# A change to a kernel

A Trainium2 kernel in raw Bass. Each change is traced through the code before it is run; then its result is given, and at the end why.

## The inputs

From the reference program:

~~~python
kernel_name = 'mk_seq_postln_d1_jaxref_r8_c61703'
_drawn_inputs = setup_inputs
def setup_inputs(seed: int=0):
    np.random.seed(seed)
    _w = jnp.asarray
    def _L0_attn_setup():
        import jax, jax.numpy as jnp
        import numpy as np
        D_MODEL = 256
        N_HEADS = 16
        HEAD_DIM = D_MODEL // N_HEADS
        ROPE_THETA = 10000.0
        BATCH = 2
        SEQ_LEN = 256
        def _apply_rope(x):
            S = x.shape[2]
            inv_freq = 1.0 / ROPE_THETA ** (jnp.arange(0, HEAD_DIM, 2, dtype=jnp.float32) / HEAD_DIM)
            t = jnp.arange(S, dtype=jnp.float32)
            freqs = jnp.outer(t, inv_freq)
            cos = jnp.cos(freqs)
            sin = jnp.sin(freqs)
            x1 = x[..., 0::2]
            x2 = x[..., 1::2]
            rot = jnp.stack([x1 * cos - x2 * sin, x1 * sin + x2 * cos], axis=-1)
            return rot.reshape(x.shape)
        key = jax.random.key(seed)
        ks = jax.random.split(key, 5)
        scale = 1.0 / np.sqrt(D_MODEL)
        x = jax.random.normal(ks[0], (BATCH, SEQ_LEN, D_MODEL), dtype=jnp.float32)
        Wq = jax.random.normal(ks[1], (D_MODEL, D_MODEL), dtype=jnp.float32) * scale
        Wk = jax.random.normal(ks[2], (D_MODEL, D_MODEL), dtype=jnp.float32) * scale
        Wv = jax.random.normal(ks[3], (D_MODEL, D_MODEL), dtype=jnp.float32) * scale
        Wo = jax.random.normal(ks[4], (D_MODEL, D_MODEL), dtype=jnp.float32) * scale
        return {'x': x, 'Wq': Wq, 'Wk': Wk, 'Wv': Wv, 'Wo': Wo}
    _L0_attn_in = _L0_attn_setup()
    def _L0_ffn_setup():
        import jax, jax.numpy as jnp
        import numpy as np
        def _sparsify_2to4(h):
            B, S, I = h.shape
            g = h.reshape(B, S, I // 4, 4)
            a = jnp.abs(g)
            _, idx = jax.lax.top_k(a, 2)
            pos = jnp.arange(4)
            mask = (pos == idx[..., 0:1]) | (pos == idx[..., 1:2])
            return (g * mask.astype(g.dtype)).reshape(B, S, I)
        key = jax.random.key(seed)
        k1, k2, k3, k4 = jax.random.split(key, 4)
        B, S, H, I = (4, 256, 256, 1024)
        x = jax.random.normal(k1, (B, S, H), dtype=jnp.float32)
        w_gate = jax.random.normal(k2, (H, I), dtype=jnp.float32) / np.sqrt(H)
        w_up = jax.random.normal(k3, (H, I), dtype=jnp.float32) / np.sqrt(H)
        w_down = jax.random.normal(k4, (I, H), dtype=jnp.float32) / np.sqrt(I)
        return {'x': x, 'w_gate': w_gate, 'w_up': w_up, 'w_down': w_down}
    _L0_ffn_in = _L0_ffn_setup()
    _d = {'L0_attn_x': _L0_attn_in['x'], 'L0_attn_Wq': _L0_attn_in['Wq'], 'L0_attn_Wk': _L0_attn_in['Wk'], 'L0_attn_Wv': _L0_attn_in['Wv'], 'L0_attn_Wo': _L0_attn_in['Wo'], 'L0_ffn_w_gate': _L0_ffn_in['w_gate'], 'L0_ffn_w_up': _L0_ffn_in['w_up'], 'L0_ffn_w_down': _L0_ffn_in['w_down']}
    _x0 = _d['L0_attn_x']
    _d['L0_attn_x'] = jax.random.normal(jax.random.fold_in(jax.random.key(seed), 1), (8, 512, 256), dtype=_x0.dtype)
    del _x0
    return _d
def setup_inputs(seed=0):
    import zlib
    import numpy as np
    out = dict(_drawn_inputs(seed))
    spreads = {}
    factors = {}
    for name, (base, spread) in spreads.items():
        noise = np.random.default_rng([zlib.crc32(name.encode()), seed]).standard_normal(out[name].shape)
        drawn = base * np.exp(spread * noise) if base else spread * noise
        out[name] = jnp.asarray(drawn.astype(out[name].dtype))
    for name, factor in factors.items():
        out[name] = (out[name] * factor).astype(out[name].dtype)
    return out
~~~

## The kernel

This version passes the check below. Parts that the changes do not touch are left out, as marked.

~~~python
from contextlib import ExitStack
import concourse.bass as bass
from concourse import mybir
f32 = mybir.dt.float32
f32r = mybir.dt.float32r
bf16 = mybir.dt.bfloat16
ALU = mybir.AluOpType
ACT = mybir.ActivationFunctionType
AX = mybir.AxisListType
P = 128
B, S, D = 8, 512, 256
H, DH = 16, 16
I = 1024
NT = S // P
NC = D // P
HH = H // 2
EPS = 1e-5
NEG = -1e30
G4 = 4
NG = H // G4
ROWS = 64
ROWS_MAX = 3 * DH
ROWS_EXP = 3 * DH + 2
SLOTS = 20
STEPS = 20
FILLS = 20
Q3, Q02, Q1 = range(3)
FILL_KIND = [(0, Q3), (0, Q02), (1, Q3), (1, Q02), (0, Q1)]
FILL_AT = -25
WTILE = [0, 2, 1, 3]
WIN = 3
FIRST = {Q3: 9, Q02: 2, Q1: 6}
MISC = [
# ... lines 34 to 37 left out
T_PART = [0, 2, 1, 3]
V_FIRST, V_LAST = 0, 3
PV_FIRST_AT, PV_REST_AT = 3, 6
ROPE_AT = [-49, -49, -48, -47, -47, -46, -45, -45, -44, -44, -43, -43]
SPLIT_AT = [-54, -53]
QUARTER_AT = [-32, -30, -25, -20]
ROPE_2_AT = [-4, -4, -4, -2, -2, -1, 0, 1, 2, 3, 4, 5]
QUARTER_2 = [-31, -31, -25, -20]
PROLOGUE = (
# ... lines 47 to 54 left out
LN_AT = [47, 48]
G_FROM, G_TO = -5, SLOTS * (B - 1) + 51
WARM_FROM, WARM, WARM_END = SLOTS * (B - 1), 2, 24
def slot_of(op, b, i):
    if (op, b, i) in PROLOGUE or (b == 0 and op == "T"):
        return None
    at = next(at for o, n, at in MISC if (o, n) == (op, i))
    if b == 2:
        at = AT_2.get((op, i), at)
    return SLOTS * b + at
def batch_at(g, at):
    b, r = divmod(g - at, SLOTS)
    return b if r == 0 and 0 <= b < B else None
def batches_of(g, op, i, later=0):
    return [b for b in range(B) if slot_of(op, b, i) == g - later]
def misc_at(g):
    return [(op, b, i) for op, i, _ in MISC for b in batches_of(g, op, i)]
def bank_uses():
    order = [x for x in PROLOGUE if x[0] != "F"] + [x for g in range(G_FROM, G_TO) for x in misc_at(g)]
    return {x: (n % 3, n // 3 + 1) for n, x in enumerate(order)}
USES = bank_uses()
def wait_apart(engine, spare, semaphore, value):
    engine.wait_ge(semaphore, value)
    if not isinstance(value, int):
        engine.sem_inc(spare, 1)
class Shared:
    def __init__(self, nc, ctx):
        def sb(name, shape, dt=f32):
            return ctx.enter_context(nc.sbuf_tensor(name, shape, dt))
        def stack(pair):
            flat = pair[:].rearrange("p l c k q -> p (l c k q)")
            return flat.rearrange("p (hh n) -> p hh n", n=S)
# ... lines 87 to 91 left out
        self.y_sb = sb("y_sb", [P, NT, D])
        self.x1_out = ctx.enter_context(nc.semaphore("x1_out"))
# ... lines 94 to 96 left out
        self.weights_in = ctx.enter_context(nc.semaphore("ffn_weights_in"))
        self.xr_in = ctx.enter_context(nc.semaphore("xr_in"))
        self.w_parts = ctx.enter_context(nc.semaphore("w_parts"))
    def xr(self):
        return self.xh0[:].rearrange("p c n -> p (c n)").rearrange("p (t d) -> p t d", d=D).bitcast(f32)
    def halves(self):
        return [self.v_sb0[:].rearrange("p t h c -> p t (h c)"), self.qk_rot[:]]
    def raw_weights(self):
        gate, up = [h.rearrange("p (c n) m -> p c (n m)", c=NC) for h in self.halves()]
        down = [t[:].rearrange("p a n -> p (a n)") for t in (self.xT_sb, self.qk_raw)]
        return [gate, up, *down]
def attention_phase(nc, x, xT, wqkvT, woT, cos, sin, ffn_weights, q_parts, k_parts, x1, shared):
    ctx = ExitStack()
    with ctx:
        def sb(name, shape, dt=f32):
            return ctx.enter_context(nc.sbuf_tensor(name, shape, dt))
        def sem(name):
            return ctx.enter_context(nc.semaphore(name))
# ... lines 115 to 123 left out
        mhalf = sb("mhalf", [P, NT])
# ... lines 125 to 149 left out
        y_sb = shared.y_sb
        stats = sb("stats", [P, NT, 6])
        meanvar = sb("meanvar", [P, NT, 2])
        vare = sb("vare", [P, NT])
        rstd = sb("rstd", [P, NT])
        mrstd = sb("mrstd", [P, NT])
        mx_ps = ctx.enter_context(nc.psum_tensor("mx_ps", [P, 2, S], f32))
        ex_ps = ctx.enter_context(nc.psum_tensor("ex_ps", [P, 2, S], f32))
        pv_ps = ctx.enter_context(nc.psum_tensor("pv_ps", [P, S], f32))
        mi_ps = [ctx.enter_context(nc.psum_tensor(f"mi_ps{i}", [P, S], f32)) for i in range(3)]
# ... lines 160 to 162 left out
        const_s = sem("const_s")
# ... lines 164 to 192 left out
        stat = sem("stat")
        mv = sem("mv")
        rs = sem("rs")
        ln = sem("ln")
        x1_out = shared.x1_out
        PER_SPILL, PER_STACK, PER_NM = 4 * 16, 8 * 16, 4 * 16
        PV_PER, MASKS, LN_PER = 2 * NG, 4 * NG, 4
        def bank_of(op, b, i):
            return mi_ps[USES[op, b, i][0]]
        def wait_made(engine, op, b, i):
            bank, use = USES[op, b, i]
            engine.wait_ge(mi_full[bank], use)
        def made(op, b, i):
            return mi_full[USES[op, b, i][0]]
        def wait_evacuated(engine, op, b, i):
            bank, use = USES[op, b, i]
            engine.wait_ge(mi_ev[bank], use)
        def evacuated(op, b, i):
            return mi_ev[USES[op, b, i][0]]
        fourfold = [prob0[:].rearrange("p g n -> p (g n)"), prob13[:].rearrange("p g n -> p (g n)"),
                    oT_sb[0][:].rearrange("p g n -> p (g n)"), v_sb[1][:].rearrange("p t h c -> p (t h c)")]
        def rotated(b):
            return oT_sb[1] if b == 1 else qk_rot
        def fill_banks(b, f):
            return ex_ps if b == 0 and f % 2 else mx_ps
# ... lines 218 to 260 left out
            def load_xT(b):
                sp.wait_ge(x_split, 2 * b)
                sp.dma_start(xT_sb[:], xT[b].rearrange("(c p) n -> p c n", p=P)).then_inc(xT_in, 16)
# ... lines 264 to 295 left out
            def load_x(b):
                if b > 0:
                    sp.wait_ge(x1_out, 16 * b)
                sp.dma_start(y_sb[:], x[b].rearrange("(t p) d -> p t d", p=P)).then_inc(x_in, 16)
            def store_x1(b):
                sp.wait_ge(ln, NT * (b + 1))
                sp.dma_start(x1[b].rearrange("(t p) d -> p t d", p=P), y_sb[:]).then_inc(x1_out, 16)
            def load_ffn_weights():
                sp.wait_ge(pv_done, PV_PER * (B - 1))
                for dst, src in zip(shared.raw_weights(), ffn_weights):
                    sp.dma_start(dst, src).then_inc(shared.weights_in, 16)
                sp.wait_ge(x1_out, 16)
                sp.dma_start(shared.xr(), x1[0].rearrange("(t p) d -> p t d", p=P)).then_inc(shared.xr_in, 16)
# ... lines 309 to 352 left out
            def split_high(b):
                pool.wait_ge(xT_in, 16 * (b + 1))
                if b >= 2:
                    wait_made(pool, "V", b - 2, V_LAST)
                nc.gpsimd.tensor_scalar(xh[b % 2][:], xT_sb[:], 1.0, None, ALU.mult).then_inc(x_split, 1)
            def split_low(b):
                pool.wait_ge(x_split, 2 * b + 1)
                nc.gpsimd.tensor_tensor(xl[b % 2][:], xT_sb[:], xh[b % 2][:].bitcast(f32),
                                        ALU.subtract).then_inc(x_split, 1)
            def keep_causal(block, n):
                nc.gpsimd.affine_select(out=block, in_=block, compare_op=ALU.is_ge, fill=0.0, base=0,
                                        pattern=[[0, n], [1, P]], channel_multiplier=-1).then_inc(masked, 1)
# ... lines 365 to 375 left out
            def layer_norm(b):
                pool.wait_ge(mv, NT * (b + 1))
                if b > 0:
                    pool.wait_ge(ln, NT * b)
                nc.gpsimd.tensor_scalar(vare[:], meanvar[:, :, 1], EPS, None, ALU.add).then_inc(rs, 1)
                pool.wait_ge(rs, LN_PER * b + 1)
                nc.gpsimd.tensor_tensor(rstd[:], vare[:], mhalf[:], ALU.pow).then_inc(rs, 1)
                pool.wait_ge(rs, LN_PER * b + 2)
                nc.gpsimd.tensor_tensor(mrstd[:], meanvar[:, :, 0], rstd[:], ALU.mult).then_inc(rs, 1)
                pool.wait_ge(rs, LN_PER * b + 3)
                nc.gpsimd.tensor_scalar(mrstd[:], mrstd[:], -1.0, None, ALU.mult).then_inc(rs, 1)
# ... lines 387 to 416 left out
            def ev_qk(b, t):
                wait_made(act, "QK", b, t)
                if NT * b + t >= 2:
                    act.wait_ge(rope, 3 * (NT * b + t - 2) + 2)
                nc.scalar.activation(qk_raw[:, t % 2, :], bank_of("QK", b, t)[:], ACT.Copy).then_inc(
                    evacuated("QK", b, t), 1)
# ... lines 423 to 446 left out
            def high_replica(i):
                wait_made(act, "R", 0, i)
                if i >= 4:
                    wait_evacuated(act, "R", 0, i - 4)
                nc.scalar.activation(part_h[:, i % 4, :], bank_of("R", 0, i)[:], ACT.Copy).then_inc(rep_h, 1)
# ... lines 452 to 465 left out
            def ev_nm(b):
                wait_made(act, "nm", b, 0)
                if b > 0:
                    act.wait_ge(nm_dma, PER_NM * b)
                nc.scalar.activation(nmaxT_h[:], bank_of("nm", b, 0)[0:H, :], ACT.Copy).then_inc(nm_h, 1)
            def high_aT(b, c):
                wait_made(act, "aT", b, c)
                if b > 0:
                    wait_made(act, "Wo", b - 1, 1)
                nc.scalar.activation(aT_h[:, c, :], bank_of("aT", b, c)[:], ACT.Copy).then_inc(aT_hs, 1)
# ... lines 476 to 484 left out
            def ev_oT(b, j):
                act.wait_ge(pv_done, PV_PER * b + 2 * j + 2)
                if j == 0 and b > 1:
                    for t in range(NT):
                        wait_made(act, "O", b - 2, t)
                nc.scalar.activation(oT_sb[b % 2][:, j, :], pv_ps[:], ACT.Copy).then_inc(oT_ev, 1)
            def apply_norm(b, u):
                act.wait_ge(rs, LN_PER * (b + 1))
                for t in (2 * u, 2 * u + 1):
                    nc.scalar.activation(y_sb[:, t, :], y_sb[:, t, :], ACT.Identity, bias=mrstd[:, t:t + 1],
                                         scale=rstd[:, t:t + 1]).then_inc(ln, 1)
# ... lines 496 to 606 left out
            def low_aT(b, c):
                dve.wait_ge(aT_hs, NC * b + c + 1)
                nc.vector.tensor_tensor(aT_l[:, c, :], bank_of("aT", b, c)[:], aT_h[:, c, :].bitcast(f32),
                                        ALU.subtract).then_inc(evacuated("aT", b, c), 1)
            def residual(b, u):
                wait_made(dve, "Wo", b, u)
                dve.wait_ge(x_in, 16 * (b + 1))
                y = y_sb[:, 2 * u:2 * u + 2, :]
                nc.vector.tensor_tensor(y, bank_of("Wo", b, u)[:].rearrange("p (t d) -> p t d", t=2), y,
                                        ALU.add).then_inc(evacuated("Wo", b, u), 1)
            def statistics(b, u):
                wait_evacuated(dve, "Wo", b, u)
                if b > 0:
                    dve.wait_ge(mv, NT * b)
                for t in (2 * u, 2 * u + 1):
                    nc.vector.bn_stats(stats[:, t, :], y_sb[:, t, :]).then_inc(stat, 1)
            def mean_and_variance(b):
                for t in range(NT):
                    dve.wait_ge(stat, NT * b + t + 1)
                    if b > 0:
                        dve.wait_ge(rs, LN_PER * b)
                    nc.vector.bn_aggr(meanvar[:, t, :], stats[:, t, :]).then_inc(mv, 1)
# ... lines 629 to 682 left out
            def start_bank(op, b, i):
                bank, use = USES[op, b, i]
                if use > 1:
                    pe.wait_ge(mi_ev[bank], use - 1)
                return mi_ps[bank]
            def three_terms(out, lh, ll, rh, rl):
                terms = [(a, r, c) for c in range(NC) for a, r in ((lh, rh), (lh, rl), (ll, rh))]
                for n, (a, r, c) in enumerate(terms):
                    last = nc.tensor.matmul(out, a(c), r(c), start=n == 0, stop=n == len(terms) - 1)
                return last
# ... lines 693 to 821 left out
            def pv_product(b, j, kt, probs):
                for g in range(G4):
                    last = nc.tensor.matmul(pv_ps[32 * g:32 * g + 32, P * kt:], v_sb[b % 2][:, kt, G4 * j + g, :],
                                            probs(g), start=kt == 0, stop=kt == 2, skip_group_check=True)
                return last
# ... lines 827 to 834 left out
            def pv_rest(b, j):
                pe.wait_ge(masked, MASKS * b + 4 * j + 4)
                pv_product(b, j, 1, lambda g: prob13[:, g, 0:3 * P])
                pv_product(b, j, 3, lambda g: prob13[:, g, 3 * P:])
                pv_product(b, j, 2, lambda g: prob2[:, 2 * (g % 2) + g // 2, :]).then_inc(pv_done, 1)
            def stay_warm(n):
                pe.wait_ge(mx_read, FILLS * B)
                for _ in range(n):
                    nc.tensor.matmul(mx_ps[:, 0, :], wqkv_h[:, 0, 0:P], wqkv_h[:, 0, 0:S], start=True, stop=True)
# ... lines 844 to 883 left out
            stay_warm(WARM_END)
NK = I // P
HALVES = NK // 4
CMP = 10
HIGHS = 2 * HALVES
LN_STEPS = 4
DOWN_AFTER = {5: (0,), 6: (1,), 7: (2, 3)}
XT_AFTER = {1: 0, 5: 1}
def ffn_phase(nc, x1, out, shared):
    ctx = ExitStack()
    with ctx:
        def sb(name, shape, dt=f32):
            return ctx.enter_context(nc.sbuf_tensor(name, shape, dt))
        def sem(name):
            return ctx.enter_context(nc.semaphore(name))
        def ps(name, shape):
            return ctx.enter_context(nc.psum_tensor(name, shape, f32))
        wg_h, wg_l, wu_h, wu_l = [pair[:, part] for pair in (shared.gate, shared.up) for part in range(2)]
        wd_h, wd_l = [sb(n, [P, NK, D], f32r) for n in ("wd_h", "wd_l")]
        ident = shared.ident
        mhalf = sb("mhalf2", [P, NT])
        xr = shared.xr()
        xh = [sb(f"x1h{i}", [P, NC, S], f32r) for i in range(2)]
        xl = [sb(f"x1l{i}", [P, NC, S], f32r) for i in range(2)]
        h = shared.halves()
        g_sb = shared.qk_raw
        y_sb = [shared.xT_sb[:].rearrange("p c (t d) -> p (c t) d", d=D), shared.y_sb[:]]
        mag = sb("mag", [P, 4, S])
        ext = sb("ext", [P, 4, S])
        win = sb("win", [P, 2, 2, S], bf16)
        lim = sb("lim", [P, 4, S], bf16)
        hm_h = [sb(f"hm_h{i}", [P, NK, S], f32r) for i in range(2)]
        hm_l = [sb(f"hm_l{i}", [P, NK, S], f32r) for i in range(2)]
        stats = sb("stats2", [P, NT, 6])
        vare = sb("vare2", [P, NT])
        meanvar = [sb(f"meanvar2_{i}", [P, NT, 2]) for i in range(2)]
        rstd = [sb(f"rstd2_{i}", [P, NT]) for i in range(2)]
        mrstd = [sb(f"mrstd{i}", [P, NT]) for i in range(2)]
        g_ps = [ps(f"g_ps{i}", [P, S]) for i in range(2)]
        u_ps = [ps(f"u_ps{i}", [P, S]) for i in range(2)]
        d_ps = [ps(f"d_ps{i}", [P, S]) for i in range(2)]
        x_ps = ps("x_ps", [P, S])
        w_high = sem("f_w_high")
        w_low = sem("f_w_low")
        const_s = sem("f_const")
        xr_in = shared.xr_in
        y_in = sem("y_in")
        xt_done = sem("xt_done")
# ... lines 932 to 936 left out
        h_s = sem("h_s")
        mag_s = sem("mag_s")
        cmp_s = sem("cmp_s")
        hm_hs = sem("hm_hs")
        hm_ls = [sem(f"hm_ls{a}") for a in range(HALVES)]
        d_done = sem("d_done")
        res = sem("f_res")
        stat = sem("f_stat")
        mv = sem("f_mv")
        rs = sem("f_rs")
        ln = sem("f_ln")
        y_out = sem("y_out")
        spare_pool, spare_dve, spare_sp = sem("f_spare_pool"), sem("f_spare_dve"), sem("f_spare_sp")
        def down_bank(b, t):
            if isinstance(b, int) and b == B - 1:
                return (d_ps[0], d_ps[1], g_ps[0], g_ps[1])[t][:]
            return d_ps[t % 2][:]
        def x_bank(b, c):
            return (d_ps[0] if isinstance(b, int) and b == 0 and c == 1 else x_ps)[:]
        block = ctx.enter_context(nc.Block())
        @block.sync
        def _(sp):
            def load_xr(b):
                sp.wait_ge(xt_done, NC * b)
                sp.dma_start(xr, x1[b].rearrange("(t p) d -> p t d", p=P)).then_inc(xr_in, 16)
            def load_y(b, par):
                sp.dma_start(y_sb[par], x1[b].rearrange("(t p) d -> p t d", p=P)).then_inc(y_in, 16)
            def iteration(b, par, X=True, Dn=True):
                if Dn and not (isinstance(b, int) and b == B - 1):
                    sp.wait_ge(y_in, 16 * (b + 1))
                    load_y(b + 1, 1 - par)
                if X:
                    load_xr(b + 3)
                if Dn:
                    sp.wait_ge(ln, NT * (b + 1))
                    sp.dma_start(out[b].rearrange("(t p) d -> p t d", p=P), y_sb[par]).then_inc(y_out, 16)
                    wait_apart(sp, spare_sp, y_out, 16 * (b + 1))
            load_xr(1)
            sp.wait_ge(shared.x1_out, 16 * B)
            sp.wait_ge(w_low, 2)
            load_y(0, 0)
            iteration(-1, 1, Dn=False)
            with sp.Fori(0, 2) as i:
                iteration(2 * i, 0)
                iteration(2 * i + 1, 1)
            iteration(4, 0)
            for b in range(5, B):
                iteration(b, b % 2, X=False)
        @block.gpsimd
        def _(pool):
            nc.gpsimd.memset(mhalf[:], -0.5).then_inc(const_s, 1)
            pool.wait_ge(const_s, 1)
            def low_hm(b, par):
                pool.wait_ge(hm_hs, HIGHS * b + 2)
                nc.gpsimd.tensor_tensor(hm_l[par][:, 0:4, :], h[0][:], hm_h[par][:, 0:4, :].bitcast(f32),
                                        ALU.subtract).then_inc(hm_ls[0], 1)
            def layer_norm(b, par):
                wait_apart(pool, spare_pool, mv, NT * (b + 1))
                nc.gpsimd.tensor_scalar(vare[:], meanvar[par][:, :, 1], EPS, None, ALU.add).then_inc(rs, 1)
                pool.wait_ge(rs, LN_STEPS * b + 1)
                nc.gpsimd.tensor_tensor(rstd[par][:], vare[:], mhalf[:], ALU.pow).then_inc(rs, 1)
                pool.wait_ge(rs, LN_STEPS * b + 2)
                nc.gpsimd.tensor_tensor(mrstd[par][:], meanvar[par][:, :, 0], rstd[par][:], ALU.mult).then_inc(rs, 1)
                wait_apart(pool, spare_pool, rs, LN_STEPS * b + 3)
                nc.gpsimd.tensor_scalar(mrstd[par][:], mrstd[par][:], -1.0, None, ALU.mult).then_inc(rs, 1)
            low_hm(0, 0)
            with pool.Fori(0, 3) as i:
                low_hm(2 * i + 1, 1)
                layer_norm(2 * i, 0)
                low_hm(2 * i + 2, 0)
                layer_norm(2 * i + 1, 1)
            low_hm(7, 1)
            layer_norm(6, 0)
            layer_norm(7, 1)
        @block.scalar
        def _(act):
            raw = shared.raw_weights()
            def high_down(a):
                nc.scalar.activation(wd_h[:, 4 * a:4 * a + 4, :].rearrange("p k d -> p (k d)"), raw[2 + a],
                                     ACT.Copy).then_inc(w_high, 1)
            def high_x(b, c, par):
                act.wait_ge(xt_done, NC * b + c + 1)
                nc.scalar.activation(xh[par][:, c, :], x_bank(b, c), ACT.Copy).then_inc(xt_h, 1)
            def silu(b, k):
                act.wait_ge(g_done, NK * b + k + 1)
                if not (isinstance(b, int) and b == 0 and k < 2):
                    act.wait_ge(h_s, NK * b + k - 1)
                nc.scalar.activation(g_sb[:, k % 2, :], g_ps[k % 2][:], ACT.Silu).then_inc(silu_s, 1)
            def magnitude(b, a):
                act.wait_ge(h_s, NK * b + 4 * a + 4)
                if not (isinstance(b, int) and b == 0 and a == 0):
                    act.wait_ge(cmp_s, CMP * (HALVES * b + a - 1) + 3)
                nc.scalar.activation(mag[:], h[a][:], ACT.Abs).then_inc(mag_s, 1)
            def high_hm(b, a, par):
                for r in range(2):
                    act.wait_ge(cmp_s, CMP * (HALVES * b + a) + 9 + r)
                    nc.scalar.activation(hm_h[par][:, 4 * a + 2 * r:4 * a + 2 * r + 2, :], h[a][:, 2 * r:2 * r + 2, :],
                                         ACT.Copy).then_inc(hm_hs, 1)
            def apply_norm(b, par):
                act.wait_ge(rs, LN_STEPS * (b + 1))
                for t in range(NT):
                    nc.scalar.activation(y_sb[par][:, t, :], y_sb[par][:, t, :], ACT.Identity, bias=mrstd[par][:, t:t + 1],
                                         scale=rstd[par][:, t:t + 1]).then_inc(ln, 1)
            def iteration(b, par, G=True, X=True, Dn=True, norm=True):
                if G:
                    for k in range(NK):
                        silu(b + 1, k)
                        if norm and k == 2:
                            apply_norm(b - 1, 1 - par)
                        if X and k in XT_AFTER:
                            high_x(b + 2, XT_AFTER[k], par)
                        if k == 3 and Dn:
                            high_hm(b, 1, par)
                        if k == 4:
                            magnitude(b + 1, 0)
                        if k == 7:
                            high_hm(b + 1, 0, 1 - par)
                            magnitude(b + 1, 1)
                else:
                    high_hm(b, 1, par)
                    apply_norm(b - 1, 1 - par)
            for c in range(NC):
                high_x(0, c, 0)
            for a in range(HALVES):
                high_down(a)
            act.wait_ge(w_low, 2)
            iteration(-1, 1, Dn=False, norm=False)
            iteration(0, 0, norm=False)
            with act.Fori(0, 2) as i:
                iteration(2 * i + 1, 1)
                iteration(2 * i + 2, 0)
            iteration(5, 1)
            iteration(6, 0, X=False)
            iteration(7, 1, G=False, X=False)
            apply_norm(7, 1)
        @block.vector
        def _(dve):
            raw = shared.raw_weights()
            def low_down(a):
                dve.wait_ge(w_high, 1 + a)
                nc.vector.tensor_tensor(wd_l[:, 4 * a:4 * a + 4, :].rearrange("p k d -> p (k d)"), raw[2 + a],
                                        wd_h[:, 4 * a:4 * a + 4, :].rearrange("p k d -> p (k d)").bitcast(f32),
                                        ALU.subtract).then_inc(w_low, 1)
            def low_x(b, c, par):
                dve.wait_ge(xt_h, NC * b + c + 1)
                nc.vector.tensor_tensor(xl[par][:, c, :], x_bank(b, c), xh[par][:, c, :].bitcast(f32),
                                        ALU.subtract).then_inc(xt_l, 1)
            def product(b, k):
                dve.wait_ge(silu_s, NK * b + k + 1)
                dve.wait_ge(u_done, NK * b + k + 1)
                if k % 4 == 0 and not (isinstance(b, int) and b == 0):
                    dve.wait_ge(hm_ls[k // 4], (1 + k // 4) * b)
                nc.vector.tensor_tensor(h[k // 4][:, k % 4, :], u_ps[k % 2][:], g_sb[:, k % 2, :],
                                        ALU.mult).then_inc(h_s, 1)
            def compare(b, a, q):
                base = CMP * (HALVES * b + a)
                m = mag[:].rearrange("p (r e) n -> p r e n", r=2)
                if q == 0:
                    dve.wait_ge(mag_s, HALVES * b + a + 1)
                    if not (isinstance(b, int) and b == 0 and a == 0):
                        dve.wait_ge(cmp_s, base)
                    nc.vector.tensor_tensor(ext[:, 1:3, :], m[:, :, 0], m[:, :, 1], ALU.max).then_inc(cmp_s, 1)
                    nc.vector.tensor_tensor(ext[:, 0:4:3, :], m[:, :, 0], m[:, :, 1], ALU.min).then_inc(cmp_s, 1)
                elif q == 1:
                    nc.vector.tensor_tensor(win[:, :, 0], m[:, :, 0], m[:, :, 1], ALU.is_ge).then_inc(cmp_s, 1)
                    dve.wait_ge(cmp_s, base + 3)
                    nc.vector.tensor_scalar(win[:, :, 1], win[:, :, 0], -1.0, 1.0, ALU.mult,
                                            ALU.add).then_inc(cmp_s, 1)
                    nc.vector.tensor_tensor(lim[:, 0:2, :], ext[:, 0:2, :], ext[:, 2:4, :],
                                            ALU.is_ge).then_inc(cmp_s, 1)
                    dve.wait_ge(cmp_s, base + 5)
                    nc.vector.tensor_scalar(lim[:, 2:4, :], lim[:, 0:2, :], -1.0, 1.0, ALU.mult,
                                            ALU.add).then_inc(cmp_s, 1)
                elif q == 2:
                    dve.wait_ge(cmp_s, base + 6)
                    nc.vector.tensor_tensor(win[:], win[:], lim[:, 1:3, None, :].broadcast_to([P, 2, 2, S]),
                                            ALU.min).then_inc(cmp_s, 1)
                    dve.wait_ge(cmp_s, base + 7)
                    nc.vector.tensor_tensor(win[:], win[:], lim[:, 0:4:3, None, :].broadcast_to([P, 2, 2, S]),
                                            ALU.max).then_inc(cmp_s, 1)
                else:
                    dve.wait_ge(cmp_s, base + 8)
                    for r in range(2):
                        nc.vector.tensor_tensor(h[a][:, 2 * r:2 * r + 2, :], h[a][:, 2 * r:2 * r + 2, :],
                                                win[:, r], ALU.mult).then_inc(cmp_s, 1)
            def low_hm(b, par):
                for r in range(2):
                    k = 4 + 2 * r
                    dve.wait_ge(hm_hs, HIGHS * b + 3 + r)
                    nc.vector.tensor_tensor(hm_l[par][:, k:k + 2, :], h[1][:, 2 * r:2 * r + 2, :],
                                            hm_h[par][:, k:k + 2, :].bitcast(f32), ALU.subtract).then_inc(hm_ls[1], 1)
            def residual(b, t, par):
                dve.wait_ge(d_done, NT * b + t + 1)
                if t == 0:
                    dve.wait_ge(y_in, 16 * (b + 1))
                nc.vector.tensor_tensor(y_sb[par][:, t, :], down_bank(b, t)[:, 0:D], y_sb[par][:, t, :], ALU.add).then_inc(res, 1)
            def statistics(b, t, par):
                dve.wait_ge(res, NT * b + t + 1)
                nc.vector.bn_stats(stats[:, t, :], y_sb[par][:, t, :]).then_inc(stat, 1)
            def residual_and_statistics(b, t, par):
                residual(b, t, par)
                if t:
                    statistics(b, t - 1, par)
                if t == NT - 1:
                    statistics(b, t, par)
                    for n in range(NT):
                        wait_apart(dve, spare_dve, stat, NT * b + n + 1)
                        nc.vector.bn_aggr(meanvar[par][:, n, :], stats[:, n, :]).then_inc(mv, 1)
            def iteration(b, par, G=True, X=True, Dn=True):
                if G:
                    for k in range(NK):
                        if k == 4 and Dn:
                            low_hm(b, par)
                        product(b + 1, k)
                        if X and k in XT_AFTER:
                            low_x(b + 2, XT_AFTER[k], par)
                        if k < 3 and Dn:
                            compare(b, 1, k + 1)
                        if k >= 4:
                            compare(b + 1, 0, k - 4)
                        if Dn and k in DOWN_AFTER:
                            for t in DOWN_AFTER[k]:
                                residual_and_statistics(b, t, par)
                    compare(b + 1, 1, 0)
                else:
                    for q in range(1, 4):
                        compare(b, 1, q)
                    low_hm(b, par)
                    for t in range(NT):
                        residual_and_statistics(b, t, par)
            for c in range(NC):
                low_x(0, c, 0)
            for a in range(HALVES):
                low_down(a)
# ... lines 1171 to 1177 left out
        def _(pe):
            def project(b, k, par):
# ... lines 1180 to 1182 left out
                for dst, wh, wl, read, inc in ((g_ps, wg_h, wg_l, silu_s, g_done), (u_ps, wu_h, wu_l, h_s, u_done)):
                    if not first:
                        pe.wait_ge(read, NK * b + k - 1)
                    n = 0
                    for c in range(NC):
# ... lines 1188 to 1190 left out
                            n += 1
                    last.then_inc(inc, 1)
            def down_last(b, par):
                def terms(tiles, pairs, first=False, last=False):
                    for t in range(NT):
                        tok = slice(P * t, P * t + P)
                        todo = [(hm, w, k) for k in tiles for hm, w in pairs]
                        for n, (hm, w, k) in enumerate(todo):
                            product = nc.tensor.matmul(down_bank(b, t)[:, 0:D], hm[par][:, k, tok], w[:, k, :],
                                                       start=first and n == 0, stop=last and n == len(todo) - 1)
                        if last:
                            product.then_inc(d_done, 1)
                high = ((hm_h, wd_h), (hm_h, wd_l))
                low = ((hm_l, wd_h),)
                pe.wait_ge(res, NT * b)
                pe.wait_ge(hm_ls[0], b + 1)
                terms(range(4), high + low, first=True)
                for r in range(2):
                    pe.wait_ge(hm_hs, HIGHS * b + 3 + r)
                    terms(range(4 + 2 * r, 6 + 2 * r), high)
                pe.wait_ge(hm_ls[1], 2 * (b + 1))
                terms(range(4, NK), low, last=True)
            def down(b, t, par):
                if t == 0:
                    for a in range(HALVES):
                        pe.wait_ge(hm_ls[a], (1 + a) * (b + 1))
                if t >= 2:
                    pe.wait_ge(res, NT * b + t - 1)
                tok = slice(P * t, P * t + P)
                n = 0
                for k in range(NK):
                    for hm, w in ((hm_h, wd_h), (hm_h, wd_l), (hm_l, wd_h)):
                        last = nc.tensor.matmul(d_ps[t % 2][:, 0:D], hm[par][:, k, tok], w[:, k, :],
                                                start=n == 0, stop=n == 3 * NK - 1)
                        n += 1
                last.then_inc(d_done, 1)
# ... lines 1227 to 1234 left out
            def iteration(b, par, G=True, X=True, Dn=True):
                if G:
                    for k in range(NK):
                        project(b + 1, k, 1 - par)
                        if X and k in XT_AFTER:
                            transpose_x(b + 2, XT_AFTER[k])
                        if Dn and k in DOWN_AFTER:
                            for t in DOWN_AFTER[k]:
                                down(b, t, par)
                else:
                    down_last(b, par)
# ... lines 1246 to 1254 left out
def build(nc, x, xT, wqkvT, woT, wg, wu, wd, cos, sin, out):
    q_parts = nc.dram_tensor("q_parts", (2, H, 2 * DH, S), f32, kind="Internal").ap()
    k_parts = nc.dram_tensor("k_parts", (2, H, 2 * DH, S), f32, kind="Internal").ap()
    x1 = nc.dram_tensor("x1", (B, S, D), f32, kind="Internal").ap()
# ... lines 1259 to 1265 left out
def kernel(**inputs):
# ... lines 1267 to 1286 left out
    args = [nc.dram_tensor(n, v.shape, mybir.dt.from_np(v.dtype), kind="ExternalInput").ap()
            for n, v in arrays.items()]
    out = nc.dram_tensor("out", (B, S, D), f32, kind="ExternalOutput").ap()
# ... lines 1290 to 1293 left out
~~~

## The check

Each version is built for the chip and then run in the instruction-level simulator with its race detector on. The run must end, and the outputs must be finite and agree with the reference within bounds. A version can fail by a data race, a semaphore race, a deadlock, NaN or inf, wrong values, a read of memory that it has not written, or a refusal by the build. The simulator fills memory that was never written with NaN and refuses most reads of bytes that still belong to an earlier tile.

## Change 1, to the kernel above

~~~diff
--- before.py
+++ after.py
@@ -884,9 +884,10 @@
             stay_warm(WARM_END)
 NK = I // P
 HALVES = NK // 4
-CMP = 10
+CMP = 12
 HIGHS = 2 * HALVES
-LN_STEPS = 4
+LN_STEPS = 2
+LAST_CMP = 11
 DOWN_AFTER = {5: (0,), 6: (1,), 7: (2, 3)}
 XT_AFTER = {1: 0, 5: 1}
 def ffn_phase(nc, x1, out, shared):
@@ -901,21 +902,17 @@
         wg_h, wg_l, wu_h, wu_l = [pair[:, part] for pair in (shared.gate, shared.up) for part in range(2)]
         wd_h, wd_l = [sb(n, [P, NK, D], f32r) for n in ("wd_h", "wd_l")]
         ident = shared.ident
-        mhalf = sb("mhalf2", [P, NT])
         xr = shared.xr()
         xh = [sb(f"x1h{i}", [P, NC, S], f32r) for i in range(2)]
         xl = [sb(f"x1l{i}", [P, NC, S], f32r) for i in range(2)]
         h = shared.halves()
         g_sb = shared.qk_raw
         y_sb = [shared.xT_sb[:].rearrange("p c (t d) -> p (c t) d", d=D), shared.y_sb[:]]
-        mag = sb("mag", [P, 4, S])
-        ext = sb("ext", [P, 4, S])
-        win = sb("win", [P, 2, 2, S], bf16)
-        lim = sb("lim", [P, 4, S], bf16)
+        mag = [sb(f"mag{a}", [P, 4, S]) for a in range(HALVES)]
+        c_x, c_yz, c_st = [sb(n, [P, 4, S], bf16) for n in ("c_x", "c_yz", "c_st")]
         hm_h = [sb(f"hm_h{i}", [P, NK, S], f32r) for i in range(2)]
         hm_l = [sb(f"hm_l{i}", [P, NK, S], f32r) for i in range(2)]
         stats = sb("stats2", [P, NT, 6])
-        vare = sb("vare2", [P, NT])
         meanvar = [sb(f"meanvar2_{i}", [P, NT, 2]) for i in range(2)]
         rstd = [sb(f"rstd2_{i}", [P, NT]) for i in range(2)]
         mrstd = [sb(f"mrstd{i}", [P, NT]) for i in range(2)]
@@ -925,7 +922,6 @@
         x_ps = ps("x_ps", [P, S])
         w_high = sem("f_w_high")
         w_low = sem("f_w_low")
-        const_s = sem("f_const")
         xr_in = shared.xr_in
         y_in = sem("y_in")
         xt_done = sem("xt_done")
@@ -946,10 +942,10 @@
         rs = sem("f_rs")
         ln = sem("f_ln")
         y_out = sem("y_out")
-        spare_pool, spare_dve, spare_sp = sem("f_spare_pool"), sem("f_spare_dve"), sem("f_spare_sp")
+        spare_dve, spare_sp = sem("f_spare_dve"), sem("f_spare_sp")
         def down_bank(b, t):
             if isinstance(b, int) and b == B - 1:
-                return (d_ps[0], d_ps[1], g_ps[0], g_ps[1])[t][:]
+                return (g_ps[0], g_ps[1], u_ps[0], u_ps[1])[t][:]
             return d_ps[t % 2][:]
         def x_bank(b, c):
             return (d_ps[0] if isinstance(b, int) and b == 0 and c == 1 else x_ps)[:]
@@ -984,30 +980,15 @@
                 iteration(b, b % 2, X=False)
         @block.gpsimd
         def _(pool):
-            nc.gpsimd.memset(mhalf[:], -0.5).then_inc(const_s, 1)
-            pool.wait_ge(const_s, 1)
             def low_hm(b, par):
                 pool.wait_ge(hm_hs, HIGHS * b + 2)
                 nc.gpsimd.tensor_tensor(hm_l[par][:, 0:4, :], h[0][:], hm_h[par][:, 0:4, :].bitcast(f32),
                                         ALU.subtract).then_inc(hm_ls[0], 1)
-            def layer_norm(b, par):
-                wait_apart(pool, spare_pool, mv, NT * (b + 1))
-                nc.gpsimd.tensor_scalar(vare[:], meanvar[par][:, :, 1], EPS, None, ALU.add).then_inc(rs, 1)
-                pool.wait_ge(rs, LN_STEPS * b + 1)
-                nc.gpsimd.tensor_tensor(rstd[par][:], vare[:], mhalf[:], ALU.pow).then_inc(rs, 1)
-                pool.wait_ge(rs, LN_STEPS * b + 2)
-                nc.gpsimd.tensor_tensor(mrstd[par][:], meanvar[par][:, :, 0], rstd[par][:], ALU.mult).then_inc(rs, 1)
-                wait_apart(pool, spare_pool, rs, LN_STEPS * b + 3)
-                nc.gpsimd.tensor_scalar(mrstd[par][:], mrstd[par][:], -1.0, None, ALU.mult).then_inc(rs, 1)
             low_hm(0, 0)
             with pool.Fori(0, 3) as i:
                 low_hm(2 * i + 1, 1)
-                layer_norm(2 * i, 0)
                 low_hm(2 * i + 2, 0)
-                layer_norm(2 * i + 1, 1)
             low_hm(7, 1)
-            layer_norm(6, 0)
-            layer_norm(7, 1)
         @block.scalar
         def _(act):
             raw = shared.raw_weights()
@@ -1022,38 +1003,44 @@
                 if not (isinstance(b, int) and b == 0 and k < 2):
                     act.wait_ge(h_s, NK * b + k - 1)
                 nc.scalar.activation(g_sb[:, k % 2, :], g_ps[k % 2][:], ACT.Silu).then_inc(silu_s, 1)
-            def magnitude(b, a):
-                act.wait_ge(h_s, NK * b + 4 * a + 4)
-                if not (isinstance(b, int) and b == 0 and a == 0):
-                    act.wait_ge(cmp_s, CMP * (HALVES * b + a - 1) + 3)
-                nc.scalar.activation(mag[:], h[a][:], ACT.Abs).then_inc(mag_s, 1)
+            def magnitude(b, k):
+                a = k // 4
+                act.wait_ge(h_s, NK * b + k + 1)
+                if k % 4 == 0 and not (isinstance(b, int) and b == 0):
+                    act.wait_ge(cmp_s, CMP * (HALVES * (b - 1) + a) + 3)
+                nc.scalar.activation(mag[a][:, k % 4, :], h[a][:, k % 4, :], ACT.Abs).then_inc(mag_s, 1)
             def high_hm(b, a, par):
                 for r in range(2):
-                    act.wait_ge(cmp_s, CMP * (HALVES * b + a) + 9 + r)
+                    act.wait_ge(cmp_s, CMP * (HALVES * b + a) + 11 + r)
                     nc.scalar.activation(hm_h[par][:, 4 * a + 2 * r:4 * a + 2 * r + 2, :], h[a][:, 2 * r:2 * r + 2, :],
                                          ACT.Copy).then_inc(hm_hs, 1)
-            def apply_norm(b, par):
+            def last_high_hm(b, par):
+                for u in range(2):
+                    tok = slice(D * u, D * u + D)
+                    act.wait_ge(cmp_s, CMP * (HALVES * b + 1) + LAST_CMP * (u + 1))
+                    nc.scalar.activation(hm_h[par][:, 4:NK, tok], h[1][:, :, tok], ACT.Copy).then_inc(hm_hs, 1)
+            def apply_norm(b, par, tiles=range(NT)):
                 act.wait_ge(rs, LN_STEPS * (b + 1))
-                for t in range(NT):
+                for t in tiles:
                     nc.scalar.activation(y_sb[par][:, t, :], y_sb[par][:, t, :], ACT.Identity, bias=mrstd[par][:, t:t + 1],
                                          scale=rstd[par][:, t:t + 1]).then_inc(ln, 1)
             def iteration(b, par, G=True, X=True, Dn=True, norm=True):
                 if G:
                     for k in range(NK):
                         silu(b + 1, k)
+                        if k > 0:
+                            magnitude(b + 1, k - 1)
                         if norm and k == 2:
                             apply_norm(b - 1, 1 - par)
                         if X and k in XT_AFTER:
                             high_x(b + 2, XT_AFTER[k], par)
                         if k == 3 and Dn:
                             high_hm(b, 1, par)
-                        if k == 4:
-                            magnitude(b + 1, 0)
                         if k == 7:
+                            magnitude(b + 1, 7)
                             high_hm(b + 1, 0, 1 - par)
-                            magnitude(b + 1, 1)
                 else:
-                    high_hm(b, 1, par)
+                    last_high_hm(b, par)
                     apply_norm(b - 1, 1 - par)
             for c in range(NC):
                 high_x(0, c, 0)
@@ -1068,7 +1055,7 @@
             iteration(5, 1)
             iteration(6, 0, X=False)
             iteration(7, 1, G=False, X=False)
-            apply_norm(7, 1)
+            apply_norm(7, 1, range(0, NT, 2))
         @block.vector
         def _(dve):
             raw = shared.raw_weights()
@@ -1088,37 +1075,58 @@
                     dve.wait_ge(hm_ls[k // 4], (1 + k // 4) * b)
                 nc.vector.tensor_tensor(h[k // 4][:, k % 4, :], u_ps[k % 2][:], g_sb[:, k % 2, :],
                                         ALU.mult).then_inc(h_s, 1)
+            def compare_firsts(a, tok):
+                m = mag[a][:, :, tok]
+                nc.vector.tensor_tensor(c_x[:, 0:4:2, tok], m[:, 0:4:2], m[:, 1:4:2], ALU.is_ge).then_inc(cmp_s, 1)
+                nc.vector.tensor_tensor(c_yz[:, 0:2, tok], m[:, 0:2], m[:, 2:4], ALU.is_ge).then_inc(cmp_s, 1)
+            def compare_rest(a, tok, base):
+                m = mag[a][:, :, tok]
+                nc.vector.tensor_tensor(c_yz[:, 2:4, tok], m[:, 0:2], m[:, 3:1:-1], ALU.is_ge).then_inc(cmp_s, 1)
+                dve.wait_ge(cmp_s, base + 1)
+                nc.vector.tensor_scalar(c_x[:, 1, tok], c_x[:, 0, tok], 1.0, None, ALU.add).then_inc(cmp_s, 1)
+                nc.vector.tensor_scalar(c_x[:, 3, tok], c_x[:, 2, tok], -1.0, 1.0, ALU.mult, ALU.add).then_inc(cmp_s, 1)
+                dve.wait_ge(cmp_s, base + 4)
+                nc.vector.tensor_scalar(c_x[:, 0, tok], c_x[:, 0, tok], -1.0, 2.0, ALU.mult, ALU.add).then_inc(cmp_s, 1)
+            def count_and_keep(tok, base):
+                dve.wait_ge(cmp_s, base + 3)
+                nc.vector.tensor_tensor(c_st[:, 0:2, tok], c_yz[:, 0:2, tok], c_yz[:, 2:4, tok], ALU.add).then_inc(cmp_s, 1)
+                nc.vector.tensor_tensor(c_st[:, 2:4, tok], c_yz[:, 0:2, tok], c_yz[:, 3:1:-1, tok], ALU.add).then_inc(cmp_s, 1)
+                dve.wait_ge(cmp_s, base + 8)
+                nc.vector.tensor_tensor(c_yz[:, 0:2, tok], c_st[:, 0:2, tok], c_x[:, 0:2, tok], ALU.is_ge).then_inc(cmp_s, 1)
+                nc.vector.tensor_tensor(c_yz[:, 2:4, tok], c_x[:, 2:4, tok], c_st[:, 2:4, tok], ALU.is_ge).then_inc(cmp_s, 1)
             def compare(b, a, q):
                 base = CMP * (HALVES * b + a)
-                m = mag[:].rearrange("p (r e) n -> p r e n", r=2)
+                tok = slice(0, S)
                 if q == 0:
-                    dve.wait_ge(mag_s, HALVES * b + a + 1)
+                    dve.wait_ge(mag_s, NK * b + 4 * a + 4)
                     if not (isinstance(b, int) and b == 0 and a == 0):
                         dve.wait_ge(cmp_s, base)
-                    nc.vector.tensor_tensor(ext[:, 1:3, :], m[:, :, 0], m[:, :, 1], ALU.max).then_inc(cmp_s, 1)
-                    nc.vector.tensor_tensor(ext[:, 0:4:3, :], m[:, :, 0], m[:, :, 1], ALU.min).then_inc(cmp_s, 1)
+                    compare_firsts(a, tok)
                 elif q == 1:
-                    nc.vector.tensor_tensor(win[:, :, 0], m[:, :, 0], m[:, :, 1], ALU.is_ge).then_inc(cmp_s, 1)
-                    dve.wait_ge(cmp_s, base + 3)
-                    nc.vector.tensor_scalar(win[:, :, 1], win[:, :, 0], -1.0, 1.0, ALU.mult,
-                                            ALU.add).then_inc(cmp_s, 1)
-                    nc.vector.tensor_tensor(lim[:, 0:2, :], ext[:, 0:2, :], ext[:, 2:4, :],
-                                            ALU.is_ge).then_inc(cmp_s, 1)
-                    dve.wait_ge(cmp_s, base + 5)
-                    nc.vector.tensor_scalar(lim[:, 2:4, :], lim[:, 0:2, :], -1.0, 1.0, ALU.mult,
-                                            ALU.add).then_inc(cmp_s, 1)
+                    compare_rest(a, tok, base)
                 elif q == 2:
-                    dve.wait_ge(cmp_s, base + 6)
-                    nc.vector.tensor_tensor(win[:], win[:], lim[:, 1:3, None, :].broadcast_to([P, 2, 2, S]),
-                                            ALU.min).then_inc(cmp_s, 1)
-                    dve.wait_ge(cmp_s, base + 7)
-                    nc.vector.tensor_tensor(win[:], win[:], lim[:, 0:4:3, None, :].broadcast_to([P, 2, 2, S]),
-                                            ALU.max).then_inc(cmp_s, 1)
+                    count_and_keep(tok, base)
                 else:
-                    dve.wait_ge(cmp_s, base + 8)
+                    dve.wait_ge(cmp_s, base + 10)
                     for r in range(2):
                         nc.vector.tensor_tensor(h[a][:, 2 * r:2 * r + 2, :], h[a][:, 2 * r:2 * r + 2, :],
-                                                win[:, r], ALU.mult).then_inc(cmp_s, 1)
+                                                c_yz[:, 2 * r:2 * r + 2, :], ALU.mult).then_inc(cmp_s, 1)
+            def last_compare(b, u):
+                base = CMP * (HALVES * b + 1) + LAST_CMP * u
+                tok = slice(D * u, D * u + D)
+                if u == 0:
+                    dve.wait_ge(mag_s, NK * (b + 1))
+                dve.wait_ge(cmp_s, base)
+                compare_firsts(1, tok)
+                compare_rest(1, tok, base)
+                count_and_keep(tok, base)
+                dve.wait_ge(cmp_s, base + 10)
+                nc.vector.tensor_tensor(h[1][:, :, tok], h[1][:, :, tok], c_yz[:, :, tok], ALU.mult).then_inc(cmp_s, 1)
+            def last_low_hm(b, par, u):
+                tok = slice(D * u, D * u + D)
+                dve.wait_ge(hm_hs, HIGHS * b + 3 + u)
+                nc.vector.tensor_tensor(hm_l[par][:, 4:NK, tok], h[1][:, :, tok],
+                                        hm_h[par][:, 4:NK, tok].bitcast(f32), ALU.subtract).then_inc(hm_ls[1], 1)
             def low_hm(b, par):
                 for r in range(2):
                     k = 4 + 2 * r
@@ -1133,15 +1141,26 @@
             def statistics(b, t, par):
                 dve.wait_ge(res, NT * b + t + 1)
                 nc.vector.bn_stats(stats[:, t, :], y_sb[par][:, t, :]).then_inc(stat, 1)
+            def mean_and_deviation(b, par):
+                for n in range(NT):
+                    wait_apart(dve, spare_dve, stat, NT * b + n + 1)
+                    nc.vector.bn_aggr(meanvar[par][:, n, :], stats[:, n, :]).then_inc(mv, 1)
+                wait_apart(dve, spare_dve, mv, NT * (b + 1))
+                nc.vector.tensor_scalar(rstd[par][:], meanvar[par][:, :, 1], EPS, -0.5, ALU.add, ALU.mult).then_inc(rs, 1)
+                wait_apart(dve, spare_dve, rs, LN_STEPS * b + 1)
+                nc.vector.scalar_tensor_tensor(mrstd[par][:], meanvar[par][:, :, 0], -1.0, rstd[par][:], ALU.mult,
+                                               ALU.mult).then_inc(rs, 1)
             def residual_and_statistics(b, t, par):
                 residual(b, t, par)
                 if t:
                     statistics(b, t - 1, par)
                 if t == NT - 1:
                     statistics(b, t, par)
-                    for n in range(NT):
-                        wait_apart(dve, spare_dve, stat, NT * b + n + 1)
-                        nc.vector.bn_aggr(meanvar[par][:, n, :], stats[:, n, :]).then_inc(mv, 1)
+                    mean_and_deviation(b, par)
+            def last_apply_norm(b, par, t):
+                dve.wait_ge(rs, LN_STEPS * (b + 1))
+                nc.vector.tensor_scalar(y_sb[par][:, t, :], y_sb[par][:, t, :], rstd[par][:, t:t + 1],
+                                        mrstd[par][:, t:t + 1], ALU.mult, ALU.add).then_inc(ln, 1)
             def iteration(b, par, G=True, X=True, Dn=True):
                 if G:
                     for k in range(NK):
@@ -1157,13 +1176,17 @@
                         if Dn and k in DOWN_AFTER:
                             for t in DOWN_AFTER[k]:
                                 residual_and_statistics(b, t, par)
-                    compare(b + 1, 1, 0)
+                    if not (isinstance(b, int) and b + 1 == B - 1):
+                        compare(b + 1, 1, 0)
                 else:
-                    for q in range(1, 4):
-                        compare(b, 1, q)
-                    low_hm(b, par)
+                    last_compare(b, 0)
+                    last_compare(b, 1)
+                    for u in range(2):
+                        last_low_hm(b, par, u)
                     for t in range(NT):
                         residual_and_statistics(b, t, par)
+                    for t in range(1, NT, 2):
+                        last_apply_norm(b, par, t)
             for c in range(NC):
                 low_x(0, c, 0)
             for a in range(HALVES):
@@ -1191,10 +1214,10 @@
                             n += 1
                     last.then_inc(inc, 1)
             def down_last(b, par):
-                def terms(tiles, pairs, first=False, last=False):
-                    for t in range(NT):
+                def terms(tiles, ks, pairs, first=False, last=False):
+                    for t in tiles:
                         tok = slice(P * t, P * t + P)
-                        todo = [(hm, w, k) for k in tiles for hm, w in pairs]
+                        todo = [(hm, w, k) for k in ks for hm, w in pairs]
                         for n, (hm, w, k) in enumerate(todo):
                             product = nc.tensor.matmul(down_bank(b, t)[:, 0:D], hm[par][:, k, tok], w[:, k, :],
                                                        start=first and n == 0, stop=last and n == len(todo) - 1)
@@ -1202,14 +1225,17 @@
                             product.then_inc(d_done, 1)
                 high = ((hm_h, wd_h), (hm_h, wd_l))
                 low = ((hm_l, wd_h),)
-                pe.wait_ge(res, NT * b)
+                pe.wait_ge(h_s, NK * (b + 1))
+                pe.wait_ge(hm_hs, HIGHS * b + 2)
+                terms(range(NT), range(4), high, first=True)
                 pe.wait_ge(hm_ls[0], b + 1)
-                terms(range(4), high + low, first=True)
-                for r in range(2):
-                    pe.wait_ge(hm_hs, HIGHS * b + 3 + r)
-                    terms(range(4 + 2 * r, 6 + 2 * r), high)
-                pe.wait_ge(hm_ls[1], 2 * (b + 1))
-                terms(range(4, NK), low, last=True)
+                terms(range(NT), range(4), low)
+                for u in range(2):
+                    tiles = (2 * u, 2 * u + 1)
+                    pe.wait_ge(hm_hs, HIGHS * b + 3 + u)
+                    terms(tiles, range(4, NK), high)
+                    pe.wait_ge(hm_ls[1], 2 * b + 1 + u)
+                    terms(tiles, range(4, NK), low, last=True)
             def down(b, t, par):
                 if t == 0:
                     for a in range(HALVES):
~~~

### Trace

1. The hunks in order.
- Constants: CMP 10→12, LN_STEPS 4→2, new LAST_CMP 11.
- Buffers: `mhalf2`, `vare2`, `ext`, `win`, `lim` go; `mag` becomes two tiles; `c_x`, `c_yz`, `c_st` are bf16 [P,4,S].
- Semaphores: `f_const` and `f_spare_pool` go.
- `down_bank` for b=7: g_ps and u_ps banks instead of d_ps and g_ps.
- Pool: `layer_norm` removed.
- ACT: `magnitude` per k, `high_hm` thresholds 11+r, `last_high_hm`, `apply_norm` over chosen tiles.
- DVE: new comparison chain, `last_compare`, `last_low_hm`, `mean_and_deviation`, `last_apply_norm`.
- PE: `down_last` reordered, with terms by token half.

2. Space. The old comparison tiles take 8192+8192+4096+4096 = 24576 bytes; the new ones take 16384+3·4096 = 28672. Growth is 4 KiB. The second phase's own large tiles are wd 16 KiB, xh and xl 16 KiB, hm 64 KiB and compare 28 KiB, 124 KiB together. The shared ones visible by shape add about 64 KiB if gate and up are 16 KiB each. `__init__` is partly left out, so the total is not exact, but roughly 188 KiB stays under the 208 KiB that the Trainium skill's SBUF page calls usable.

3. Does the new comparison choose the two largest of four? Let x01 mean m0>=m1.
- `c_x[0]`=x01, `c_x[2]`=x23, `c_yz[0]`=y02, `c_yz[1]`=y13. With `m[:, 3:1:-1]` = m3, m2, `c_yz[2]`=z03 and `c_yz[3]`=z12.
- Then `c_x[1]`=1+x01, `c_x[3]`=1-x23, `c_x[0]`=2-x01. Sums: st0=y02+z03, st1=y13+z12, st2=y02+z12, st3=y13+z03.
- Element 0 is kept when st0>=2-x01, element 1 when st1>=1+x01. Element 2 wins (1-y02)+(1-z12)+x23, at least 2 exactly when x23>=st2. Element 3 needs 1-x23>=st3.
All four are right, ties favour the lower index, and the values 0, 1, 2 are exact in bf16.

4. Count the `cmp_s` increments: firsts 1,2; rest 3,4,5,6; count 7,8; keep 9,10; multiply 11,12. CMP=12 matches. `base + 1` covers c_x; `base + 4` covers instruction 4's read of c_x[0] before its rewrite; `base + 3` covers c_yz[2:4]; `base + 8` covers the c_x rewrites, the sums and their reads of c_yz; `base + 10` covers the masks. ACT's 11+r covers each product half. In `last_compare` one multiply gives 11; thresholds base+11 and base+22 match. For b=7 the base is 12·15=180, u=1 starts at 191. The chain closes.

5. Is `mag[a]` rewritten too early? The third increment ends its last read, and `magnitude` waits `CMP * (HALVES * (b - 1) + a) + 3` at k%4==0. For b=1, a=0 that is 3; a=1 gives 15, reached by compare(0,1,1) at DVE k=0, while ACT asks at k=5. For b=3, a=0 it is 51. No cycle: ACT k=4 supplies the fourth magnitude that DVE asks for after product k=4. ACT k=7 supplies magnitude 7 before waiting for compare(...,0,3), which precedes DVE's compare(...,1,0). For b=7 all eight magnitudes give mag_s 64, as `NK * (b + 1)` asks.

6. Does `down_last` reuse PSUM safely? `pe.wait_ge(h_s, NK * (b + 1))` is 64 at b=7: every product has read u_ps, and each waited for its silu, which read g_ps. Each token tile owns a bank and opens it with start on its first term only. Low terms of h[0] wait hm_ls[0]>=8. For u=0, hm_hs>=31 and hm_ls[1]>=15 guard tokens 0 to 255; for u=1 they are 32 and 16. DVE issues both `last_low_hm` before its residuals, so there is no cycle. d_done rises in t order.

7. Normalisation order. `mean_and_deviation` waits each stat, then mv 4(b+1), then rs 2b+1 before reading rstd; `apply_norm` waits 2(b+1). For b=0 these are 4, 1, 2; for b=3, 16, 7, 8; for b=7, 32, 15, 16. Is rstd[par] overwritten under batch b-2's reader? residual(b,0) waits y_in 16(b+1), whose load follows the store of b-2, which waits ln. Closed by `sp.wait_ge(ln, NT * (b + 1))` ahead of that store.

8. Normalisation arithmetic. The removed code formed var+EPS and then `rstd[par][:], vare[:], mhalf[:], ALU.pow` with -0.5. The added line is `nc.vector.tensor_scalar(rstd[par][:], meanvar[par][:, :, 1], EPS, -0.5, ALU.add, ALU.mult)`. Its second operation is a multiply, so rstd = -0.5·(var+EPS). Is there a later step that turns this into a reciprocal root? The next instruction is only mrstd = -mean·rstd, and both norms apply scale=rstd, bias=mrstd. None does.
With var=1 the right factor is about 1 and the computed one is about -0.5. With var=2 they are 0.707 and -1.0. The factor is never positive, so every output row comes out with flipped sign and wrong size, for every batch. All stays finite.

9. The mixed `ln` increments. In the tail ACT adds 25 to 28 for batch 6 after `last_high_hm`, and DVE adds two for batch 7 after rs 16. SP waits ln>=28 for out[6]. Does a wait put DVE behind ACT's batch 6 norms? PE needs hm_hs, raised before those norms; load_y(7) is issued before SP's ln 28 wait. No printed wait links them, so DVE increments could in principle fill that count. On an ordinary schedule ACT's four short instructions finish long before DVE's low parts, residuals and statistics. This is a possible semaphore race, against the certain fault of step 8.

10. Remaining operands. The two [P,1] scalars of `last_apply_norm` are both fp32, and DVE and ACT touch disjoint y tiles (1,3 and 0,2). `const_s` is dropped with its only printed user; the left-out tail is not guessed at.

11. Weighing: the mask, counts, banks and waits largely hold. The ln count is an unordered possibility, while the multiply in place of the power is wrong on every schedule and every batch. The forecast is finite output with the wrong values.

Verdict before the run: it gives wrong values (chance of passing: 2 in 100).

### Result

The version failed with a semaphore race.

~~~text
SemaphoreRace: DVE (I-8196) increments semaphore 173:f_ln from 28 to 29 and is not ordered after SP (I-7113)'s wait for it >= 28, which can be met by Activation (I-7606) (incremented it to 25), Activation (I-7607) (incremented it to 26), Activation (I-7608) (incremented it to 27), Activation (I-7609) (incremented it to 28) and also by Activation (I-7606) (incremented it to 25), Activation (I-7607) (incremented it to 26), Activation (I-7608) (incremented it to 27) and this update: on hardware the wait may pass after either.
~~~

## Trying a fix

Step 9 named it: `last_apply_norm` on DVE (I-8196) can raise `f_ln` while SP (I-7113) still waits for 28 from Activation's I-7606 to I-7609. DVE needs its own wait for `NT * b`. Step 8's multiply needs `ALU.pow`.

~~~diff
--- before.py
+++ after.py
@@ -1147,5 +1147,5 @@
                     nc.vector.bn_aggr(meanvar[par][:, n, :], stats[:, n, :]).then_inc(mv, 1)
                 wait_apart(dve, spare_dve, mv, NT * (b + 1))
-                nc.vector.tensor_scalar(rstd[par][:], meanvar[par][:, :, 1], EPS, -0.5, ALU.add, ALU.mult).then_inc(rs, 1)
+                nc.vector.tensor_scalar(rstd[par][:], meanvar[par][:, :, 1], EPS, -0.5, ALU.add, ALU.pow).then_inc(rs, 1)
                 wait_apart(dve, spare_dve, rs, LN_STEPS * b + 1)
                 nc.vector.scalar_tensor_tensor(mrstd[par][:], meanvar[par][:, :, 0], -1.0, rstd[par][:], ALU.mult,
@@ -1186,4 +1186,5 @@
                     for t in range(NT):
                         residual_and_statistics(b, t, par)
+                    dve.wait_ge(ln, NT * b)
                     for t in range(1, NT, 2):
                         last_apply_norm(b, par, t)
~~~

Both DVE increments now follow Activation's count of 28, so neither can replace one that SP counted. Activation's batch 7 increments follow its own 28. The wait makes no cycle: batch 6's norms need rs 14 and the last masks, both issued by DVE earlier. The power restores the reciprocal root and leaves every count alone. The remaining risk is a refusal of `ALU.pow` in this DVE form, or a fault hidden in the left-out tail. Chance of passing: 88 in 100.

The patched version was refused by the build.

~~~text
DOES NOT COMPILE: (TensorScalarPtr: I-7851)Source Kernel "kernel:"File "kernel.py",line 1149 [INTERNAL_ERROR] [NCC_IXCG864] ISA check failed
 6# 0x000056195892A59B in bin/walrus_driver
[cut]
~~~

### A second try, on top of the first

The first try's race repair is not judged by this run, because the build stopped first. The multiply of step 8 was rightly named, but its patch fell short. The refusal is an ISA check on TensorScalarPtr I-7851 at line 1149. Counted from the hunk header at 1141, that is the patched `nc.vector.tensor_scalar` with `ALU.add, ALU.pow`; the message is cut after its frames. The change moved the root to DVE, and that form cannot carry the power. This repair takes an encodable power before `mrstd`. The passing kernel had one: Pool's `tensor_tensor` on `vare` and `mhalf`. Restoring Pool's four steps keeps all `f_rs` increments on one engine and keeps DVE from waiting for Pool inside its loop, so `LN_STEPS` must be 4 again.

~~~diff
--- before.py
+++ after.py
@@ -887,5 +887,5 @@
 CMP = 12
 HIGHS = 2 * HALVES
-LN_STEPS = 2
+LN_STEPS = 4
 LAST_CMP = 11
 DOWN_AFTER = {5: (0,), 6: (1,), 7: (2, 3)}
@@ -902,4 +902,6 @@
         wg_h, wg_l, wu_h, wu_l = [pair[:, part] for pair in (shared.gate, shared.up) for part in range(2)]
         wd_h, wd_l = [sb(n, [P, NK, D], f32r) for n in ("wd_h", "wd_l")]
+        mhalf = sb("mhalf2", [P, NT])
+        vare = sb("vare2", [P, NT])
         ident = shared.ident
         xr = shared.xr()
@@ -923,4 +925,5 @@
         w_high = sem("f_w_high")
         w_low = sem("f_w_low")
+        const_s = sem("f_const")
         xr_in = shared.xr_in
         y_in = sem("y_in")
@@ -943,5 +946,5 @@
         ln = sem("f_ln")
         y_out = sem("y_out")
-        spare_dve, spare_sp = sem("f_spare_dve"), sem("f_spare_sp")
+        spare_pool, spare_dve, spare_sp = sem("f_spare_pool"), sem("f_spare_dve"), sem("f_spare_sp")
         def down_bank(b, t):
             if isinstance(b, int) and b == B - 1:
@@ -985,9 +988,24 @@
                 nc.gpsimd.tensor_tensor(hm_l[par][:, 0:4, :], h[0][:], hm_h[par][:, 0:4, :].bitcast(f32),
                                         ALU.subtract).then_inc(hm_ls[0], 1)
+            def layer_norm(b, par):
+                wait_apart(pool, spare_pool, mv, NT * (b + 1))
+                nc.gpsimd.tensor_scalar(vare[:], meanvar[par][:, :, 1], EPS, None, ALU.add).then_inc(rs, 1)
+                pool.wait_ge(rs, LN_STEPS * b + 1)
+                nc.gpsimd.tensor_tensor(rstd[par][:], vare[:], mhalf[:], ALU.pow).then_inc(rs, 1)
+                pool.wait_ge(rs, LN_STEPS * b + 2)
+                nc.gpsimd.tensor_tensor(mrstd[par][:], meanvar[par][:, :, 0], rstd[par][:], ALU.mult).then_inc(rs, 1)
+                wait_apart(pool, spare_pool, rs, LN_STEPS * b + 3)
+                nc.gpsimd.tensor_scalar(mrstd[par][:], mrstd[par][:], -1.0, None, ALU.mult).then_inc(rs, 1)
+            nc.gpsimd.memset(mhalf[:], -0.5).then_inc(const_s, 1)
+            pool.wait_ge(const_s, 1)
             low_hm(0, 0)
             with pool.Fori(0, 3) as i:
                 low_hm(2 * i + 1, 1)
+                layer_norm(2 * i, 0)
                 low_hm(2 * i + 2, 0)
+                layer_norm(2 * i + 1, 1)
             low_hm(7, 1)
+            layer_norm(6, 0)
+            layer_norm(7, 1)
         @block.scalar
         def _(act):
@@ -1146,9 +1164,4 @@
                     wait_apart(dve, spare_dve, stat, NT * b + n + 1)
                     nc.vector.bn_aggr(meanvar[par][:, n, :], stats[:, n, :]).then_inc(mv, 1)
-                wait_apart(dve, spare_dve, mv, NT * (b + 1))
-                nc.vector.tensor_scalar(rstd[par][:], meanvar[par][:, :, 1], EPS, -0.5, ALU.add, ALU.pow).then_inc(rs, 1)
-                wait_apart(dve, spare_dve, rs, LN_STEPS * b + 1)
-                nc.vector.scalar_tensor_tensor(mrstd[par][:], meanvar[par][:, :, 0], -1.0, rstd[par][:], ALU.mult,
-                                               ALU.mult).then_inc(rs, 1)
             def residual_and_statistics(b, t, par):
                 residual(b, t, par)
~~~

Every restored Pool instruction was accepted in the kernel that passed, and the two small tiles hold 16 bytes each per partition. Batch 7 now ends `f_rs` at 32, which both tail norms wait for. Pool reaches batch 6's statistics after `low_hm(7, 1)`, so DVE's wait for `f_ln` 28 closes no cycle. The new masks, banks and split tail stay. The main risk is a race in that tail that the refusal hid, or a count in a left-out line. Chance of passing: 86 in 100.

The patched version passed the check.

The run passes the check with both repairs in place; it was not run on a chip. The wait for `NT * b` cures the race, but holds DVE's batch 7 norms behind batch 6's, an overlap that a second semaphore would keep. The move of the statistics' arithmetic off Pool, with its two steps, is given up. "keeps DVE from waiting for Pool inside its loop" is false: `product` waits there for `hm_ls[0]`, which Pool raises.

## Why change 1 failed

The deciding rule is that an increment which a wait did not count, but which could replace one that it counted, must be ordered after that wait or after the increments that it counted. The message applies it: the wait "may pass after either". Before the change ACT alone incremented `ln`, in its own order.

The refusal brings a second rule: an operation that Pool's `tensor_tensor` takes need not be encodable in DVE's `tensor_scalar`. Only the form with `EPS, -0.5, ALU.add, ALU.pow` was tried on DVE.

A chip has the same hole: if DVE's increment came before ACT's fourth, the store could read a tile of batch 6 not yet normalised. ACT would have to lag far behind, so harm is possible but unlikely; not run.

The trace in hindsight. Step 9 found the race, and wrote "No printed wait links them". It then set the race aside because "On an ordinary schedule ACT's four short instructions finish long before". Timing does not order anything for a race detector: missing order is reported even when the run goes 28 to 29 in the harmless order, as here. Step 11 repeated the error by calling it "an unordered possibility" ranked below wrong values. The check's list names semaphore races, and `.then_inc(ln, 1)` on two engines was printed. The result reports the race alone and no comparison of outputs.

Step 8's fault is real by the arithmetic: `EPS, -0.5, ALU.add, ALU.mult` never forms a reciprocal root. No run shows its effect, since the first try replaced that multiply together with the repair of the race. The patched version forms the root on Pool, and its outputs agree with the reference.

To carry over. When a change lets a second engine increment a semaphore that one engine used to raise, check, for each wait on it that does not count the new increments, that they are ordered after that wait or after the increments which it counts. If neither order exists and a new increment could replace one that the wait counts, forecast the race ahead of any wrong value, however safe the timing looks.
